# A change to a kernel

A Trainium2 kernel in raw Bass. Each change is traced through the code before it is run; then its result is given, and at the end why.

## The inputs

From the reference program:

~~~python
kernel_name = 'mk_decoder_postln_d1_seqx_r4_5c2a32'
~~~

The reference program's inputs, by name, type and shape:

~~~text
x: float32 [16, 112, 256]
ctx_2048: float32 [16, 375, 512]
mask_BxS2_if0: int32 [16, 375]
L0_attn_W_in: float32 [1024, 256]
L0_attn_conv_w: float32 [512, 4]
L0_attn_conv_b: float32 [512]
L0_attn_log_dt: float32 [512]
L0_attn_log_A_real: float32 [512, 8]
L0_attn_A_imag: float32 [512, 8]
L0_attn_C_re: float32 [512, 8]
L0_attn_C_im: float32 [512, 8]
L0_attn_D: float32 [512]
L0_attn_W_out: float32 [256, 512]
L0_xattn_W_in: float32 [256, 256]
L0_xattn_b_in: float32 [256]
L0_xattn_g_res: float32 [256]
L0_xattn_g_init: float32 [512]
L0_ffn_Wr: float32 [8, 256]
L0_ffn_br: float32 [8]
L0_ffn_W1: float32 [8, 1024, 256]
L0_ffn_b1: float32 [8, 1024]
L0_ffn_W2: float32 [8, 256, 1024]
L0_ffn_b2: float32 [8, 256]
~~~

## The kernel

This version passes the check below. Parts that the changes do not touch are left out, as marked.

~~~python
from contextlib import ExitStack
import math
import numpy as np
import concourse.bass as bass
from concourse import mybir
F32 = mybir.dt.float32
BF16 = mybir.dt.bfloat16
I32 = mybir.dt.int32
ALU = mybir.AluOpType
ACT = mybir.ActivationFunctionType
AX_X = mybir.AxisListType.X
NB, L, D = 16, 112, 256
H, MODES, TAPS = 512, 8, 4
C, PATCHES = 512, 375
NE, FF = 8, 1024
T = NB * L
P = 128
HT = H // P
DT = D // P
FT = FF // P
NC = 4
CB = NB // NC
CW = CB * L
NFFT = 2 * L
PT, PP = 3, 125
LO, LA = 16, L // 16
TILES = (T - NE) // P + NE
TPE = -(-T // P)
EPS = 1e-5
EPS_R = EPS * EPS / (1 + EPS)
LOGP = -0.001
DECAY = -math.log(-math.expm1(LOGP))
BCOEF = math.exp(LOGP)
MAGIC = 1.5 * 2.0 ** 23
# ... lines 35 to 40 left out
        full = np.zeros((P, a.shape[1]), np.float32)
# ... lines 42 to 44 left out
    put("iota", np.tile(np.arange(P), (P, 1)))
# ... lines 46 to 51 left out
    put("low_reset", np.tile((np.arange(LO) > 0).astype(float), (P, NB)))
# ... lines 53 to 84 left out
def need(engine, semaphore, value):
    if not (isinstance(value, int) and value <= 0):
        engine.wait_ge(semaphore, value)
def decoder_layer(nc, ins, out):
# ... lines 89 to 91 left out
    with ExitStack() as ctx:
        def sb(name, shape, dt=F32):
            return ctx.enter_context(nc.sbuf_tensor(name, shape, dt))
        def sem(name):
            return ctx.enter_context(nc.semaphore(name))
        x2_rows = nc.dram_tensor("x2_rows", (T + 1, D), F32, kind="Internal").ap()
        ps = ctx.enter_context(nc.psum_tensor("ps", [P, 8, 512], F32))
        class Region:
            def __init__(self, tensor, words):
                self.tensor, self.words, self.used = tensor, words, 0
            def cut(self, words, rows=P):
                self.used += words
                assert self.used <= self.words, (self.used, self.words)
                return self.tensor[0:rows, self.used - words:self.used]
        consts = sb("consts", [P, n_const])
        n_early = at["eps"][1]
        def const(name, rows=P):
            a, b = at[name]
            return consts[0:rows, a:b]
        ident = const("ident")
# ... lines 112 to 114 left out
        w_x = sb("w_x", [P, DT, D])
        g_res = sb("g_res", [P, DT])
        w_r = sb("w_r", [P, DT, NE])
        b_r = sb("b_r", [L, NE])
        g_init = sb("g_init", [L, D])
        b1 = sb("b1", [P, NE * FT])
        logits = sb("logits", [L, NB * NE])
        w1_flat = sb("w1", [P, NE * DT * FF])
        w1 = w1_flat[:, :].rearrange("p (e k f) -> p e k f", e=NE, k=DT)
# ... lines 124 to 128 left out
        n_prod = LA * LO * 2 * MODES
        k_prods = [w1_flat[:, 0:n_prod], w1_flat[:, n_prod:2 * n_prod], r.cut(n_prod)]
        assert 2 * n_prod <= 5 * nm
        k_tmp = r.cut(HT * LA * MODES).rearrange("p (h a m) -> p h a m", h=HT, a=LA)
        modes_a = r.cut(HT * LA * 2 * MODES).rearrange("p (h a m) -> p h a m", h=HT, a=LA)
        modes_c = r.cut(HT * LO * 2 * MODES).rearrange("p (h c m) -> p h c m", h=HT, c=LO)
        cplx = r.cut(HT * LA * MODES * 2).rearrange("p (s h a m) -> p s h a m", s=2, h=HT, a=LA)
        kern = r.cut(HT * L).rearrange("p (h l) -> p h l", h=HT)
        kern_t = r.cut(H, L)
        log_dt, dt, d_skip = r.cut(HT), r.cut(HT), r.cut(HT)
        ssm = r.cut(4 * HT * MODES).rearrange("p (s m) -> p s m", s=4)
# ... lines 140 to 164 stand in the diff
        w2 = w2_flat[:, :].rearrange("p (e m d) -> p e m d", e=NE, m=FT)
        r = Region(w2_flat, NE * FT * D)
        x_time = r.cut(NB * H, L).rearrange("p (b h) -> p b h", b=NB)
        hid_t = r.cut(DT * T).rearrange("p (k t) -> p k t", k=DT)
        w_in = r.cut(DT * 2 * H).rearrange("p (k h) -> p k h", k=DT)
        w_out = r.cut(HT * D).rearrange("p (k d) -> p k d", k=HT)
        spec = r.cut(3 * H, L).rearrange("p (s h) -> p s h", s=3)
        shared = sb("shared", [P, 2048])
# ... lines 173 to 199 stand in the diff
        rows_t = two(D)
        y_sum, y_row = two(D), two(D)
        rows = r.cut(4 * D).rearrange("p (r n) -> p r n", r=4)
        w1_now_at = [r.used]
        r.cut(DT * FF)
        w1_now_at.append(r.used)
# ... lines 206 to 223 left out
        loaded = {k: sem("loaded_" + k) for k in (
            "consts_early", "consts", "ssm", "w_in_x", "w_in_z", "conv", "w_out", "lens", "small", "b2", "w1", "w2", "pad")}
        hid_loaded = [sem(f"hid_loaded{c}") for c in range(NC)]
        digit_step, pick_set, at_ps, mark_set, at_set = (
            sem(s) for s in ("digit_step", "pick_set", "at_ps", "mark_set", "at_set"))
        ones_set, tri_set = sem("ones_set"), sem("tri_set")
        b_step, ends_ps, ends_sb, hits_set, count_ps = (
            sem(s) for s in ("b_step", "ends_ps", "ends_sb", "hits_set", "count_ps"))
        plug_set, fall_step, decay_set, decay_kept = (
            sem(s) for s in ("plug_set", "fall_step", "decay_set", "decay_kept"))
        k_exp, k_pool, k_phase, k_recip, k_sin, k_prod_set, k_sum = (
            sem(s) for s in ("k_exp", "k_pool", "k_phase", "k_recip", "k_sin", "k_prod_set", "k_sum"))
        kern_ps, kern_sb, spec_ps, spec_set = (sem(s) for s in ("kern_ps", "kern_sb", "spec_ps", "spec_set"))
        in_ps, acc_set, tap_set, conv_done, act_x, xt_ps, xt_set = (
            sem(s) for s in ("in_ps", "acc_set", "tap_set", "conv_done", "act_x", "xt_ps", "xt_set"))
        dft_ps, prod_set, y_set, z_ps, z_set, idft_ps, gate_set, out_ps = (
            sem(s) for s in ("dft_ps", "prod_set", "y_set", "z_ps", "z_set", "idft_ps", "gate_set", "out_ps"))
        x_loaded = [sem(f"x_loaded{q}") for q in range(2)]
        c_loaded = [sem(f"c_loaded{q}") for q in range(2)]
        pre_set, bn1_set, mv1_set, nr1_step, r1_set, x1r_set, x1_set = (
# ... lines 244 to 249 stand in the diff
            sem(s) for s in ("bn2_set", "mv2_set", "nr2_step", "r2_set", "x2_set"))
        x2_stored = [sem(f"x2_stored{q}") for q in range(2)]
        x2t_ps, x2t_set, logit_ps, logit_set = (
            sem(s) for s in ("x2t_ps", "x2t_set", "logit_ps", "logit_set"))
        r_step, one_hot_set, rank_ps, experts_set, pad_set = (
            sem(s) for s in ("r_step", "one_hot_set", "rank_ps", "experts_set", "pad_set"))
        place_set, in_tile_set, parts_set, token_ps, token_set = (
            sem(s) for s in ("place_set", "in_tile_set", "parts_set", "token_ps", "token_set"))
        rows_loaded = [sem(f"rows_loaded{q}") for q in range(4)]
        rows_out = [sem(f"rows_out{q}") for q in range(4)]
        rt_ps, rt_set, w1_now_set, ht_ps, ht_set, f_ps = (
            sem(s) for s in ("rt_ps", "rt_set", "w1_now_set", "ht_ps", "ht_set", "f_ps"))
# ... lines 262 to 270 left out
        def seq(pair, q, lag):
            par, half = (q - lag) % 2, pair + (q - lag) // 2
            b = 2 * half + par
            if isinstance(b, int) and not 0 <= b < NB:
                return None, par, half
            return b, par, half
# ... lines 277 to 299 left out
        def tile_of(group, q, lag, tiles):
            place, g = (q - lag) % F_UNROLL, group + (q - lag) // F_UNROLL
            i = F_UNROLL * g + place
            if isinstance(i, int) and not 0 <= i < tiles:
                return None, place, g
            return i, place, g
        def apart(engine, *waits):
            waits = [(s, v if isinstance(v, int) else engine.snap(v)) for s, v in waits]
            if not all(isinstance(v, int) for _, v in waits):
                engine.wait_ge(loaded["consts"], 16)
# ... lines 310 to 315 stand in the diff
            sp.dma_start(lens, ins["lens"]).then_inc(loaded["lens"], 16)
            sp.dma_start(consts[:, 0:n_early], ins["consts"][:, 0:n_early]).then_inc(loaded["consts_early"], 16)
            sp.dma_start(w_in[:, :, 0:H], ins["w_in"][:, :, 0:H]).then_inc(loaded["w_in_x"], 16)
            def load_hid(c):
                sp.dma_start(hid_t[:, :, c * CW:(c + 1) * CW], ins["x_t"][:, :, c * CW:(c + 1) * CW])\
                  .then_inc(hid_loaded[c], 16)
# ... lines 322 to 331 stand in the diff
                              (u[L:L + 1, 0, :], "b_x"), (u[L:L + 1, 1, :], "b_x"),
                              (decay[L:L + 1, :], "one_row")):
                sp.dma_start(dst, ins[name]).then_inc(loaded["small"], 16)
            sp.dma_start(b_r[:, :], ins["b_r"].to_broadcast([L, NE])).then_inc(loaded["small"], 16)
# ... lines 336 to 341 stand in the diff
                if b is not None:
                    sp.wait_ge(x2_set, b + 1)
                    sp.dma_start(x2_rows[bass.ds(b * L, L), :], x2[:, par, :]).then_inc(x2_stored[par], 16)
                b, par, half = seq(pair, q, 1)
                if b is not None:
# ... lines 347 to 352 stand in the diff
                need(sp, u_set, b - 1)
                need(sp, sq_set, b - 1)
                sp.dma_start(ctx_sb[:, par, :], ins["ctx"][b, :, :]).then_inc(c_loaded[par], 16)
                need(sp, pre_set, b - 1)
                sp.dma_start(x_res[:, par, :], ins["x"][b, :, :]).then_inc(x_loaded[par], 16)
                if isinstance(b, int) and b == 0:
                    sp.wait_ge(spec_set, HT)
                    sp.wait_ge(xt_ps, HT * NC)
# ... lines 361 to 367 stand in the diff
            sp.wait_ge(cross_ps, NB)
            sp.dma_start(shared[:, :], ins["b2"].to_broadcast([P, NE * D])).then_inc(loaded["b2"], 16)
            for e in range(NE // 2, NE):
                if e == NE - 1:
                    sp.wait_ge(rows_loaded[0], 16)
                sp.dma_start(w2[:, e, :, :], ins["w2"][:, e, :, :]).then_inc(loaded["w2"], 16)
        @block.gpsimd
        def _(pool):
# ... lines 376 to 378 left out
            g.memset(small_b, 1.0).then_inc(one_set, 1)
            pool.wait_ge(loaded["consts_early"], 16)
            g.tensor_copy(pick, ident[0:LA, 0:LA].unsqueeze(2).to_broadcast([LA, LA, L])).then_inc(pick_set, 1)
            g.tensor_scalar(below, const("iota", LA)[:, 0:LA].unsqueeze(2).to_broadcast([LA, LA, L]),
                            const("part", LA), None, ALU.is_gt).then_inc(pick_set, 1)
# ... lines 384 to 457 left out
            a_r, a_i = modes_a[:, :, :, 0:MODES], modes_a[:, :, :, MODES:2 * MODES]
            mul(a_r, cplx[:, 0], cr)
            mul(k_tmp, cplx[:, 1], ci)
            sub(a_r, a_r, k_tmp)
            mul(a_i, cplx[:, 0], ci)
            mul(k_tmp, cplx[:, 1], cr)
# ... lines 464 to 487 stand in the diff
                    need(pool, idft_ps, b)
                    g.tensor_tensor(y_spec[:, 0, :], prod[:, 0, :], prod[:, 1, :], ALU.subtract)
                    g.tensor_tensor(y_spec[:, 1, :], prod[:, 2, :], prod[:, 3, :], ALU.add).then_inc(y_set, 1)
                b, par, half = seq(pair, q, 2)
                if b is not None:
# ... lines 493 to 495 left out
                    g.tensor_tensor(ve[par][:, 0:2], var.to_broadcast([L, 2]), const("eps", L), ALU.add).then_inc(nr1_step, 1)
                    pool.wait_ge(nr1_step, 2 * b + 1)
                    g.tensor_tensor(n_[:, 0:2], ve[par][:, 0:2], m_half.to_broadcast([L, 2]), ALU.pow).then_inc(nr1_step, 1)
                    apart(pool, (nr1_step, 2 * b + 2))
                    g.tensor_scalar(n_[:, 2:4], n_[:, 0:2], mean, -1.0, ALU.mult, ALU.mult).then_inc(r1_set, 1)
                b, par, half = seq(pair, q, 3)
# ... lines 502 to 558 left out
        def _(act):
# ... lines 560 to 569 left out
            def a_step(c, h):
                unit = HT * c + h
                par = h % 2
                act.wait_ge(in_ps, unit + 1)
                need(act, act_x, unit - 1)
                a.activation(conv_acc[:, par, :], ps[:, h, 0:CW], ACT.Copy, scale=conv_w[:, h, TAPS - 1:TAPS])\
                 .then_inc(acc_set, 1)
            def a_silu(unit, h):
                par = h % 2
                act.wait_ge(conv_done, unit + 1)
                need(act, xt_ps, unit - 1)
                a.activation(conv_x[:, par, :], conv_acc[:, par, :], ACT.Silu, bias=conv_b[:, h:h + 1])\
                 .then_inc(act_x, 1)
            def a_move(c, h):
                unit = HT * c + h
                act.wait_ge(xt_ps, unit + 1)
# ... lines 586 to 588 left out
            def a_unit(c, h):
                before = (c, h - 1) if h else (c - 1, HT - 1)
                if not (isinstance(c, int) and before[0] < 0):
                    a_silu(HT * c + h - 1, (h - 1) % HT)
                if not (isinstance(c, int) and (c, h) == (NC - 1, HT - 1)):
                    a_step(*((c, h + 1) if h < HT - 1 else (c + 1, 0)))
# ... lines 595 to 628 stand in the diff
                    act.wait_ge(r1_set, b + 1)
                    need(act, x1t_ps, b - 1)
                    need(act, sum2_set, b - 1)
                    a.activation(x1_r[:, par, :], x1_pre[:, par, :], ACT.Identity, scale=nr[0][par][:, 1:2],
                                 bias=nr[0][par][:, 3:4]).then_inc(x1r_set, 1)
                    a.activation(x1[:, par, :], x1_pre[:, par, :], ACT.Identity, scale=nr[0][par][:, 0:1],
                                 bias=nr[0][par][:, 2:3]).then_inc(x1_set, 1)
                b, par, half = seq(pair, q, 4)
                if b is not None:
# ... lines 638 to 640 left out
                    a.activation(x2[:, par, :], x2_sum[:, par, :], ACT.Identity, scale=nr[1][par][:, 0:1],
                                 bias=nr[1][par][:, 1:2]).then_inc(x2_set, 1)
                b, par, half = seq(pair, q, 1)
                if b is not None:
                    if isinstance(b, int) and b == 0:
                        act.wait_ge(one_set, 1)
                    act.wait_ge(c_loaded[par], 16 * (half + 1))
                    need(act, cs_set, half)
# ... lines 649 to 682 stand in the diff
                if i is not None:
                    move_rows(i, place)
                i, place, gr = tile_of(group, q, 0, tiles)
                par = place % 2
                if i is not None:
                    e = act.value_load(tile_expert[0:1, bass.ds(i, 1)], min_val=0, max_val=NE - 1)
                    act.wait_ge(ht_ps, i + 1)
                    need(act, f_ps, i - 1)
                    for m in range(FT):
                        last = a.activation(h_t[:, par, m * P:(m + 1) * P],
                                            ps[:, 2 * par + m // 4, (m % 4) * P:(m % 4 + 1) * P], ACT.Relu,
                                            bias=b1[:, bass.ds(e * FT + m, 1)])
# ... lines 695 to 701 left out
            a.activation(token_parts[:, :, 1, :], in_tile, ACT.Copy, scale=const("part", L)).then_inc(parts_set, 1)
# ... lines 703 to 706 left out
        def _(dve):
# ... lines 708 to 730 left out
            phase(v.tensor_tensor(
                theta[:, 0:nm].rearrange("p (h l m) -> p h l m", h=HT, l=NLAG),
                const("lags").unsqueeze(1).unsqueeze(3).to_broadcast([P, HT, NLAG, MODES]),
                km[:, 2, :].rearrange("p (h m) -> p h m", h=HT).unsqueeze(2).to_broadcast([P, HT, NLAG, MODES]),
                ALU.mult))
            phase(v.tensor_scalar(theta[:, nm:2 * nm], theta[:, 0:nm], 0.25, None, ALU.add))
# ... lines 737 to 755 stand in the diff
                dve.wait_ge(acc_set, unit + 1)
                acc = conv_acc[:, par, :].rearrange("p (b t) -> p b t", b=CB)
                raw = ps[:, h, 0:CW].rearrange("p (b t) -> p b t", b=CB)
                for back in range(1, TAPS):
                    tap = TAPS - 1 - back
                    ins_ = v.scalar_tensor_tensor(acc[:, :, back:L], raw[:, :, 0:L - back],
                                                  conv_w[:, h, tap:tap + 1], acc[:, :, back:L],
                                                  ALU.mult, ALU.add)
                    if back < TAPS - 1:
                        ins_.then_inc(tap_set, 1)
                        dve.wait_ge(tap_set, (TAPS - 2) * unit + back)
                    else:
                        ins_.then_inc(conv_done, 1)
            dve.wait_ge(loaded["conv"], 48)
# ... lines 770 to 790 stand in the diff
            def step(pair, q):
                b, par, half = seq(pair, q, 0)
                if b is not None:
                    dve.wait_ge(dft_ps, b + 1)
                    dve.wait_ge(spec_set, HT)
                    need(dve, y_set, b)
# ... lines 797 to 814 stand in the diff
                    dve.wait_ge(out_ps, b + 1)
                    dve.wait_ge(x_loaded[par], 16 * (half + 1))
                    need(dve, x1_set, b - 1)
                    v.tensor_tensor(x1_pre[:, par, :], ps[0:L, 4, 0:D], x_res[:, par, :], ALU.add).then_inc(pre_set, 1)
# ... lines 819 to 822 left out
                b, par, half = seq(pair, q, 3)
                if b is not None:
                    dve.wait_ge(cross_ps, b + 1)
# ... lines 826 to 828 left out
                    v.tensor_tensor(s2, ps[0:L, 6, 0:D], x1[:, par, :], ALU.add).then_inc(sum2_set, 1)
                    dve.wait_ge(sum2_set, b + 1)
                    v.bn_stats(bn[1], s2).then_inc(bn2_set, 1)
                    apart(dve, (bn2_set, b + 1), (r2_set, b - 1))
                    v.bn_aggr(mv[1][par], bn[1]).then_inc(mv2_set, 1)
                b, par, half = seq(pair, q, 4)
                if b is not None:
# ... lines 836 to 848 stand in the diff
                     .then_inc(decay_set, 1)
            b_steps(dve, step)
            done = 0
# ... lines 852 to 857 left out
            dve.wait_ge(x2t_set, NB)
# ... lines 859 to 949 left out
        def _(pe):
# ... lines 951 to 953 left out
            for k in range(PT):
                last = m.transpose(ps[0:PP, 6, k * NB:(k + 1) * NB], ends[:, 2, k * PP:(k + 1) * PP],
                                   ident[0:NB, 0:NB])
            last.then_inc(ends_ps, 1)
            def a_in(c, h):
                unit = HT * c + h
                need(pe, conv_done, unit - HT + 1)
                for k in range(DT):
                    last_ = m.matmul(ps[:, h, 0:CW], w_in[:, k, h * P:(h + 1) * P],
                                     hid_t[:, k, bass.ds(c * CW, CW)], start=(k == 0), stop=(k == DT - 1))
                last_.then_inc(in_ps, 1)
            def a_turn(unit, h):
                pe.wait_ge(act_x, unit + 1)
                need(pe, xt_set, unit - 1)
                for b in range(CB):
                    last_ = m.transpose(ps[0:L, 4 + h % 2, b * P:(b + 1) * P],
                                        conv_x[:, h % 2, b * L:(b + 1) * L], ident)
                last_.then_inc(xt_ps, 1)
            def a_unit(c, h):
                a_in(c, h)
                a_turn(HT * c + h - 2, (h - 2) % HT)
            pe.wait_ge(loaded["w_in_x"], 16)
# ... lines 976 to 1002 stand in the diff
            a_turn(HT * NC - 1, HT - 1)
            pe.wait_ge(xt_set, HT * NC)
            def transform(pair, q):
                b, par, half = seq(pair, q, 0)
                if b is not None:
                    need(pe, prod_set, b)
# ... lines 1009 to 1052 stand in the diff
                    need(pe, gate_set, b)
                    for h in range(HT):
                        for s, name in enumerate(("g_re", "g_im")):
                            last_ = m.matmul(ps[:, 3, h * L:(h + 1) * L], y_spec[:, s, h * P:(h + 1) * P],
                                             const(name, L), start=(s == 0), stop=(s == 1))
                    last_.then_inc(idft_ps, 1)
                b, par, half = seq(pair, q, 3)
                if b is not None:
                    pe.wait_ge(x1r_set, b + 1)
                    need(pe, x1t_set, b)
                    for k in range(DT):
                        last_ = m.transpose(ps[:, 5, k * L:(k + 1) * L], x1_r[:, par, k * P:(k + 1) * P],
                                            ident[0:L, 0:L])
                    last_.then_inc(x1t_ps, 1)
# ... lines 1067 to 1072 stand in the diff
                                         start=(h == 0), stop=(h == HT - 1))
                    last_.then_inc(out_ps, 1)
                b, par, half = seq(pair, q, 4)
                if b is not None:
                    pe.wait_ge(x2_set, b + 1)
                    need(pe, x2t_set, b)
                    need(pe, logit_set, b)
                    for k in range(DT):
                        last_ = m.transpose(ps[:, 7, k * L:(k + 1) * L], x2[:, par, k * P:(k + 1) * P],
                                            ident[0:L, 0:L])
                    last_.then_inc(x2t_ps, 1)
# ... lines 1084 to 1090 stand in the diff
                                 start=(k == 0), stop=False)
                    pe.wait_ge(u_set, b + 1)
                    pe.wait_ge(decay_kept, b + 1)
                    m.matmul(ps[0:L, 6, 0:D], decay_b[:, par, :], u[:, par, :], start=False, stop=True)\
                     .then_inc(cross_ps, 1)
                b, par, half = seq(pair, q, 4)
                if b is not None:
                    pe.wait_ge(x2t_set, b + 1)
                    for k in range(DT):
                        last_ = m.matmul(ps[0:L, 7, 256:256 + NE], x2_t[:, par, k * L:(k + 1) * L], w_r[:, k, :],
# ... lines 1101 to 1109 left out
            for b in range(NB):
                pe.wait_ge(place_set, b + 1)
                for part in range(2):
                    last = m.matmul(ps[:, 2, 0:TILES], in_place[:, b, :], token_parts[:, b, part, :],
# ... lines 1114 to 1188 left out
    arrays, ins = {}, {}
# ... lines 1190 to 1192 left out
        ins[name] = nc.dram_tensor(f"in_{name}", x.shape, _mybir.dt.from_np(x.dtype), kind="ExternalInput").ap()
# ... lines 1194 to 1197 left out
~~~

## The check

Each version is built for the chip and then run in the instruction-level simulator with its race detector on. The run must end, and the outputs must be finite and agree with the reference within bounds. A version can fail by a data race, a semaphore race, a deadlock, NaN or inf, wrong values, a read of memory that it has not written, or a refusal by the build. The simulator fills memory that was never written with NaN and refuses most reads of bytes that still belong to an earlier tile. The race detector takes semaphore waits and drains, with what follows from them, as order. Queue order serves between TensorE's matmuls and transposes, except in the row-tile case below; on another engine it does not order a compute instruction's write after an earlier compute instruction's read, whatever the distance. It also counts as data races, when nothing orders them, two engines on one PSUM bank and 32-partition quadrant, reads included; two matmuls from different row tiles of one tiling mode into one bank and quadrant; and two Pool instructions in which different Q7 cores both read or both write the same 16 partitions, the cores being counted from each operand's start partition. A wait on an engine's compute instruction covers its earlier compute instructions. Most reads of SBUF or PSUM bytes last written under another tensor's name are refused, padding included.

## Change 1, to the kernel above

~~~diff
--- before.py
+++ after.py
@@ -140,25 +140,18 @@
         km = r.cut(24 * HT * MODES).rearrange("p (s m) -> p s m", s=24)
         conv_w = r.cut(HT * TAPS).rearrange("p (h w) -> p h w", h=HT)
         conv_b = r.cut(HT)
-        conv_acc = r.cut(2 * CW).rearrange("p (r n) -> p r n", r=2)
         conv_x = r.cut(2 * CW).rearrange("p (r n) -> p r n", r=2)
         hits_at = r.used
         r.cut(5 * PATCHES)
-        q = Region(sb("digits", [P, 1848]), 1848)
-        digits = q.cut(2 * PT * NB, PP).rearrange("p (s n) -> p s n", s=2)
-        hit_hi = q.cut(PT * NB * 8 // 2, PP).bitcast(BF16).rearrange("p (n a) -> p n a", a=8)
-        hit_lo = q.cut(PT * NB * LO // 2, PP).bitcast(BF16).rearrange("p (n c) -> p n c", c=LO)
-        pick = q.cut(LA * L // 2, LA).bitcast(BF16).rearrange("p (a s) -> p a s", a=LA)
-        below = q.cut(LA * L // 2, LA).bitcast(BF16).rearrange("p (a s) -> p a s", a=LA)
-        marks = q.cut(NB * LO, LA)
-        ends_at = q.cut(NB * LO // 2, LA).bitcast(BF16)
+        k_prods.append(w1_flat[:, hits_at:hits_at + n_prod])
         lens = w1_flat[0:NB, hits_at:hits_at + PATCHES].bitcast(I32)
         ends = w1_flat[0:NB, hits_at + PATCHES:hits_at + 5 * PATCHES].rearrange("b (s n) -> b s n", s=4)
         assert hits_at >= 3 * DT * FF
         ends_t = r.cut(PT * NB, PP)
         pad_row = r.cut(D, 1)
         assert r.used >= 3 * DT * FF
-        k_prods.append(r.cut(n_prod))
+        z_late = NE * DT * FF - 2 * CB * HT * L
+        assert r.used <= z_late
         fall = k_prods[3][0:L, 0:T]
         dt_count, recip_count, mag_count = [], [], []
         w2_flat = sb("w2", [P, NE * FT * D])
@@ -173,27 +166,41 @@
         plug = shared[0:L, 0:T]
         decay = shared[0:L + 1, 0:T]
         b2 = shared[:, :].rearrange("p (e d) -> p e d", e=NE)
-        N_B = 10960
+        N_B = 14544
         stage_b = sb("stage_b", [P, N_B])
         r = Region(stage_b, N_B)
         def two(words, rows=P):
             return r.cut(2 * words, rows).rearrange("p (r n) -> p r n", r=2)
+        z_parts = [r.cut(2 * CB * HT * L), w1_flat[:, z_late:NE * DT * FF]]
+        conv_acc = r.cut(2 * CW).rearrange("p (r n) -> p r n", r=2)
+        def z_chunk(c):
+            return z_parts[c // 2][:, c % 2 * CB * HT * L:(c % 2 + 1) * CB * HT * L]\
+                .rearrange("p (b h t) -> p b h t", b=CB, h=HT)
         prod = r.cut(4 * H, L).rearrange("p (s h) -> p s h", s=4)
         y_spec = r.cut(2 * H, L).rearrange("p (s h) -> p s h", s=2)
-        z_act, gated = two(HT * L), two(HT * L)
+        gated = two(HT * L)
         x_res, x1, x2_sum, x2, ctx_sb = two(D, L), two(D, L), two(D, L), two(D, L), two(C, L)
+        late = r.used
         x1_pre, x1_r = two(D, L), two(D, L)
         x1_t, x2_t = two(DT * L), two(DT * L)
         u = two(D, L + 1)
         decay_b = two(L, L + 1)
         ctx_sq = r.cut(C // 2, L).bitcast(BF16)
         small_b = r.cut(80, L + 1)
+        q = Region(stage_b[:, late:late + 1848], 1848)
+        digits = q.cut(2 * PT * NB, PP).rearrange("p (s n) -> p s n", s=2)
+        hit_hi = q.cut(PT * NB * 8 // 2, PP).bitcast(BF16).rearrange("p (n a) -> p n a", a=8)
+        hit_lo = q.cut(PT * NB * LO // 2, PP).bitcast(BF16).rearrange("p (n c) -> p n c", c=LO)
+        pick = q.cut(LA * L // 2, LA).bitcast(BF16).rearrange("p (a s) -> p a s", a=LA)
+        below = q.cut(LA * L // 2, LA).bitcast(BF16).rearrange("p (a s) -> p a s", a=LA)
+        marks = q.cut(NB * LO, LA)
+        ends_at = q.cut(NB * LO // 2, LA).bitcast(BF16)
         bn = [small_b[0:L, 0:6], small_b[0:L, 6:12]]
         mv = [[small_b[0:L, 12 + 4 * n + 2 * q:14 + 4 * n + 2 * q] for q in range(2)] for n in range(2)]
         nr = [[small_b[0:L, 20 + 8 * n + 4 * q:24 + 8 * n + 4 * q] for q in range(2)] for n in range(2)]
         cs = small_b[0:L, 36:38]
         cs_eps = small_b[0:L, 38:40]
-        rr = small_b[:, 44:46]
+        rr = [small_b[:, 60 + 2 * n:62 + 2 * n] for n in range(2)]
         ve = [small_b[0:L, 46 + 4 * q:49 + 4 * q] for q in range(2)]
         r = Region(stage_b, N_B)
         h_t = two(FF)
@@ -244,6 +251,7 @@
             sem(s) for s in ("pre_set", "bn1_set", "mv1_set", "nr1_step", "r1_set", "x1r_set", "x1_set"))
         sq_set, cs_step, cs_set, u_set, one_set = (
             sem(s) for s in ("sq_set", "cs_step", "cs_set", "u_set", "one_set"))
+        gains_set = sem("gains_set")
         x1t_ps, x1t_set, cross_ps, sum2_set = (
             sem(s) for s in ("x1t_ps", "x1t_set", "cross_ps", "sum2_set"))
         bn2_set, mv2_set, nr2_step, r2_set, x2_set = (
@@ -310,6 +318,12 @@
             for s, v in waits:
                 need(engine, s, v)
         K_PHASE = 4
+        UNITS = HT * NC
+        Z_EARLY, Z_TAIL = 2, 9
+        def count_bank(n):
+            return 5 - n // 2 % 2
+        def z_bank(unit):
+            return 6 + unit % 2
         block = ctx.enter_context(nc.Block())
         @block.sync
         def _(sp):
@@ -322,10 +336,10 @@
             load_hid(0)
             for dst, name in ((conv_w, "conv_w"), (conv_b, "conv_b"), (d_skip, "d_skip")):
                 sp.dma_start(dst, ins[name]).then_inc(loaded["conv"], 16)
+            sp.dma_start(w_in[:, :, H:2 * H], ins["w_in"][:, :, H:2 * H]).then_inc(loaded["w_in_z"], 16)
             for c in range(1, NC):
                 load_hid(c)
             sp.dma_start(consts[:, n_early:], ins["consts"][:, n_early:]).then_inc(loaded["consts"], 16)
-            sp.dma_start(w_in[:, :, H:2 * H], ins["w_in"][:, :, H:2 * H]).then_inc(loaded["w_in_z"], 16)
             sp.dma_start(w_out, ins["w_out"]).then_inc(loaded["w_out"], 16)
             for dst, name in ((w_x[:, :, :], "w_x"), (g_res[:, :], "g_res"), (w_r[:, :, :], "w_r"),
                               (b1[:, :], "b1"),
@@ -336,6 +350,9 @@
             sp.dma_start(g_init[:, :], ins["g_init"].to_broadcast([L, D])).then_inc(loaded["small"], 16)
             sp.wait_ge(pad_set, 1)
             sp.dma_start(x2_rows[T:T + 1, :], pad_row).then_inc(loaded["pad"], 16)
+            def load_w1(n, gates):
+                need(sp, gate_set, gates)
+                sp.dma_start(w1[:, n // 2, n % 2, :], ins["w1"][:, n // 2, n % 2, :]).then_inc(loaded["w1"], 16)
             w2_pieces = ins["w2"].rearrange("p e m d -> p (e m d)")
             def step(pair, q):
                 b, par, half = seq(pair, q, 4)
@@ -347,6 +364,8 @@
                     sp.wait_ge(dft_ps, b + 1)
                     sp.dma_start(w2_flat[:, bass.ds(b * H, H)], w2_pieces[:, bass.ds(b * H, H)])\
                       .then_inc(loaded["w2"], 16)
+                if b is not None and b + 1 in (14, 15, 16):
+                    load_w1(b, 2 * (b - 6))
                 b, par, half = seq(pair, q, 0)
                 if b is None:
                     return
@@ -361,7 +380,8 @@
                     sp.wait_ge(loaded["pad"], 16)
                 if b >= PRO:
                     sp.wait_ge(decay_set, 1)
-                sp.dma_start(w1[:, half, par, :], ins["w1"][:, half, par, :]).then_inc(loaded["w1"], 16)
+                if b <= 12:
+                    load_w1(b, 10 if b == 12 else 0)
             b_steps(sp, step)
             sp.wait_ge(out_ps, NB)
             sp.wait_ge(gate_set, NB)
@@ -464,24 +484,30 @@
             add(a_i, a_i, k_tmp)
             scale(a_i, a_i, -1.0)
             for h in range(HT):
-                for a in range(LA):
-                    last = g.tensor_tensor(
-                        k_prods[h][:, a * LO * 2 * MODES:(a + 1) * LO * 2 * MODES].rearrange("p (c m) -> p c m", c=LO),
-                        modes_c[:, h], modes_a[:, h, a].unsqueeze(1).to_broadcast([P, LO, 2 * MODES]), ALU.mult)
-                last.then_inc(k_prod_set, 1)
+                if h == HT - 1:
+                    pool.wait_ge(ends_sb, 1)
+                g.tensor_tensor(k_prods[h].rearrange("p (a c m) -> p a c m", a=LA, c=LO),
+                                modes_c[:, h].unsqueeze(1).to_broadcast([P, LA, LO, 2 * MODES]),
+                                modes_a[:, h].unsqueeze(2).to_broadcast([P, LA, LO, 2 * MODES]), ALU.mult)\
+                 .then_inc(k_prod_set, 1)
             m_half = const("m_half", L)
             pool.wait_ge(loaded["consts"], 16)
             g.tensor_copy(tri16[:, :], const("earlier", L)).then_inc(tri_set, 1)
             g.tensor_copy(iota16[:, :], const("iota", L)).then_inc(tri_set, 1)
+            pool.wait_ge(loaded["small"], 16 * 9)
+            for k in range(DT):
+                g.tensor_scalar(w_x[:, k, :], w_x[:, k, :], g_res[:, k:k + 1], (1 + EPS) ** -0.5, ALU.mult, ALU.mult)\
+                 .then_inc(gains_set, 1)
+            g.tensor_scalar(g_init[:, :], g_init[:, :], BCOEF, 0.0, ALU.mult, ALU.add).then_inc(gains_set, 1)
             pool.wait_ge(one_set, 1)
             def step(pair, q):
                 b, par, half = seq(pair, q, 1)
                 if b is not None and par == 1:
                     pool.wait_ge(sq_set, b + 1)
-                    need(pool, decay_kept, b - 1)
+                    need(pool, decay_kept, b - 3)
                     g.tensor_tensor(cs_eps, cs, const("eps", L)[:, 0:1].to_broadcast([L, 2]), ALU.add).then_inc(cs_step, 1)
                     pool.wait_ge(cs_step, half + 1)
-                    g.tensor_tensor(rr[0:L, :], cs_eps, m_half.to_broadcast([L, 2]), ALU.pow).then_inc(cs_set, 1)
+                    g.tensor_tensor(rr[half % 2][0:L, :], cs_eps, m_half.to_broadcast([L, 2]), ALU.pow).then_inc(cs_set, 1)
                 b, par, half = seq(pair, q, 0)
                 if b is not None:
                     pool.wait_ge(prod_set, b + 1)
@@ -595,34 +621,42 @@
                 before2 = (c, h - 2) if h >= 2 else (c - 1, h + HT - 2)
                 if not (isinstance(c, int) and before2[0] < 0):
                     a_move(*before2)
+            def a_gate(unit):
+                act.wait_ge(z_ps, unit + 1)
+                a.activation(z_chunk(unit // HT)[:, :, unit % HT, :],
+                             ps[:, z_bank(unit), 0:CW].rearrange("p (b t) -> p b t", b=CB), ACT.Silu).then_inc(z_set, 1)
+            def a_kernel(h):
+                tile = slice(h * P, (h + 1) * P)
+                act.wait_ge(kern_ps, h + 1)
+                a.activation(kern_t[:, tile], ps[0:L, 0, tile], ACT.Copy).then_inc(kern_sb, 1)
+            def a_spectrum(h):
+                tile = slice(h * P, (h + 1) * P)
+                act.wait_ge(spec_ps, h + 1)
+                a.activation(spec[:, :, tile], ps[0:L, 1:4, tile], ACT.Copy).then_inc(spec_set, 1)
+            plug_at = plug.rearrange("p (b a c) -> p a b c", b=NB, a=LA)
+            def a_plug(n):
+                act.wait_ge(count_ps, n // 2 + 1)
+                a.activation(plug_at[:, n], ps[0:L, count_bank(n), n % 2 * NB * LO:(n % 2 + 1) * NB * LO]
+                             .rearrange("p (b c) -> p b c", b=NB), ACT.Relu, bias=const("m_one", L)).then_inc(plug_set, 1)
             act.wait_ge(loaded["conv"], 48)
             a_step(0, 0)
-            for h in range(HT):
-                a_unit(0, h)
-                if h == 0:
+            for unit in range(UNITS):
+                a_unit(unit // HT, unit % HT)
+                if unit == 0:
                     act.wait_ge(k_phase, K_PHASE)
                     a.activation(theta, theta, ACT.Sin, scale=TWO_PI_BELOW).then_inc(k_sin, 1)
-                if h == 1:
-                    act.wait_ge(count_ps, 1)
-                    plug_at = plug.rearrange("p (b a c) -> p a b c", b=NB, a=LA)
-                    for n in range(LA):
-                        a.activation(plug_at[:, n], ps[0:L, 4 + n // 2, n % 2 * NB * LO:(n % 2 + 1) * NB * LO]
-                                     .rearrange("p (b c) -> p b c", b=NB), ACT.Relu, bias=const("m_one", L))\
-                         .then_inc(plug_set, 1)
-            with act.Fori(1, NC - 1) as c:
-                for h in range(HT):
-                    a_unit(c, h)
-            for h in range(HT):
-                a_unit(NC - 1, h)
-            a_silu(HT * NC - 1, HT - 1)
+                if 0 < unit <= Z_EARLY:
+                    a_gate(unit - 1)
+            a_silu(UNITS - 1, HT - 1)
             a_move(NC - 1, HT - 2)
             a_move(NC - 1, HT - 1)
+            a_gate(2)
+            a_gate(3)
             for h in range(HT):
-                tile = slice(h * P, (h + 1) * P)
-                act.wait_ge(kern_ps, h + 1)
-                a.activation(kern_t[:, tile], ps[0:L, 4, tile], ACT.Copy).then_inc(kern_sb, 1)
-                act.wait_ge(spec_ps, h + 1)
-                a.activation(spec[:, :, tile], ps[0:L, 5:8, tile], ACT.Copy).then_inc(spec_set, 1)
+                a_kernel(h)
+                a_gate(4 + h)
+                a_spectrum(h)
+            a_gate(8)
             def step(pair, q):
                 b, par, half = seq(pair, q, 3)
                 if b is not None:
@@ -649,34 +683,42 @@
                     need(act, sq_set, b)
                     a.activation(ctx_sq, ctx_sb[:, par, :], ACT.Square, scale=C ** -0.5, accum_out=cs[:, par:par + 1])\
                      .then_inc(sq_set, 1)
-                b, par, half = seq(pair, q, 2)
+                b, par, half = seq(pair, q, 3)
                 if b is not None:
                     act.wait_ge(decay_set, 1)
                     act.wait_ge(cs_set, half + 1)
                     need(act, cross_ps, b - 1)
-                    a.activation(decay_b[:, par, :], decay[:, bass.ds(b * L, L)], ACT.Copy, scale=rr[:, par:par + 1])\
-                     .then_inc(decay_kept, 1)
-                b, par, half = seq(pair, q, 0)
-                if b is not None:
-                    act.wait_ge(z_ps, b + 1)
-                    need(act, gate_set, b - 1)
-                    a.activation(z_act[:, par, :], ps[:, 2, 0:HT * L], ACT.Silu).then_inc(z_set, 1)
-                b, par, half = seq(pair, q, 3)
-                if b is not None:
-                    act.wait_ge(x1t_ps, b + 1)
-                    need(act, cross_ps, b - 1)
-                    a.activation(x1_t[:, par, :], ps[:, 5, 0:DT * L], ACT.Copy).then_inc(x1t_set, 1)
-                b, par, half = seq(pair, q, 4)
-                if b is not None:
-                    act.wait_ge(x2t_ps, b + 1)
-                    need(act, logit_ps, b - 1)
-                    a.activation(x2_t[:, par, :], ps[:, 7, 0:DT * L], ACT.Copy).then_inc(x2t_set, 1)
-                if isinstance(pair, int) and (pair, q) == (0, 0):
+                    a.activation(decay_b[:, par, :], decay[:, bass.ds(b * L, L)], ACT.Copy,
+                                 scale=rr[half % 2][:, par:par + 1]).then_inc(decay_kept, 1)
+                if (pair, q) == (0, 0):
+                    a_gate(9)
+                    a_gate(10)
+                if (pair, q) == (0, 1):
+                    a_gate(11)
+                    a_gate(12)
+                    for n in range(4):
+                        a_plug(n)
+                    a_gate(13)
+                if (pair, q) == (1, 0):
+                    a_gate(14)
+                    for n in range(4, LA):
+                        a_plug(n)
+                    a_gate(15)
                     act.wait_ge(k_sum, 2 * HT)
                     act.wait_ge(plug_set, LA)
                     a.activation(fall, plug, ACT.Relu, bias=const("m_part", L)).then_inc(fall_step, 1)
                     act.wait_ge(fall_step, 1)
                     a.activation(fall, fall, ACT.Exp, scale=-DECAY).then_inc(fall_step, 1)
+                b, par, half = seq(pair, q, 3)
+                if b is not None:
+                    act.wait_ge(x1t_ps, b + 1)
+                    need(act, cross_ps, b - 1)
+                    a.activation(x1_t[:, par, :], ps[:, 5, 0:DT * L], ACT.Copy).then_inc(x1t_set, 1)
+                b, par, half = seq(pair, q, 4)
+                if b is not None:
+                    act.wait_ge(x2t_ps, b + 1)
+                    need(act, logit_ps, b - 1)
+                    a.activation(x2_t[:, par, :], ps[:, 7, 0:DT * L], ACT.Copy).then_inc(x2t_set, 1)
             b_steps(act, step)
             def f_step(group, q, tiles=TILES):
                 i, place, gr = tile_of(group, q, -1, tiles)
@@ -737,19 +779,6 @@
             phase(v.tensor_scalar(turns, theta, MAGIC, MAGIC, ALU.add, ALU.subtract))
             v.tensor_tensor(theta, theta, turns, ALU.subtract).then_inc(k_phase, 1)
             assert done + 1 == K_PHASE
-            dve.wait_ge(ends_sb, 1)
-            hi, lo = digits[:, 0, :], digits[:, 1, :]
-            v.tensor_scalar(hi, ends_t, 1 / LO, 0.5 / LO - 0.5, ALU.mult, ALU.add).then_inc(digit_step, 1)
-            dve.wait_ge(digit_step, 1)
-            v.tensor_scalar(hi, hi, MAGIC, MAGIC, ALU.add, ALU.subtract).then_inc(digit_step, 1)
-            dve.wait_ge(digit_step, 2)
-            v.scalar_tensor_tensor(lo, hi, -float(LO), ends_t, ALU.mult, ALU.add).then_inc(digit_step, 1)
-            dve.wait_ge(digit_step, 3)
-            n_ends = PT * NB
-            for o, digit, base in ((hit_hi[:, :, 0:LA], hi, LA), (hit_lo, lo, LO)):
-                v.tensor_tensor(o, const("iota", PP)[:, 0:base].unsqueeze(1).to_broadcast([PP, n_ends, base]),
-                                digit.unsqueeze(2).to_broadcast([PP, n_ends, base]), ALU.is_equal)\
-                 .then_inc(hits_set, 1)
             def a_step(c, h):
                 unit = HT * c + h
                 par = h % 2
@@ -770,21 +799,27 @@
             dve.wait_ge(k_pool, recip_count[0])
             v.reciprocal(km[:, 5, :], km[:, 5, :]).then_inc(k_recip, 1)
             v.reciprocal(km[:, 6, :], km[:, 6, :]).then_inc(k_recip, 1)
-            dve.wait_ge(at_ps, 1)
-            v.tensor_scalar(marks, ps[0:LA, 6, 0:NB * LO], 1.0, None, ALU.min).then_inc(mark_set, 1)
-            dve.wait_ge(mark_set, 1)
-            v.tensor_tensor_scan(ends_at, const("low_reset", LA), marks, 0.0, ALU.mult, ALU.add).then_inc(at_set, 1)
-            for h in range(HT):
-                a_step(0, h)
-            with dve.Fori(1, NC) as c:
-                for h in range(HT):
-                    a_step(c, h)
+            for unit in range(UNITS):
+                a_step(unit // HT, unit % HT)
             for h in range(HT):
                 dve.wait_ge(k_prod_set, h + 1)
                 v.tensor_reduce(kern[:, h, :], k_prods[h].rearrange("p (l m) -> p l m", m=2 * MODES), AX_X, ALU.add)\
                  .then_inc(k_sum, 1)
                 dve.wait_ge(k_sum, 2 * h + 1)
                 v.tensor_tensor(kern[:, h, 0:1], kern[:, h, 0:1], d_skip[:, h:h + 1], ALU.add).then_inc(k_sum, 1)
+            dve.wait_ge(ends_sb, 1)
+            hi, lo = digits[:, 0, :], digits[:, 1, :]
+            v.tensor_scalar(hi, ends_t, 1 / LO, 0.5 / LO - 0.5, ALU.mult, ALU.add).then_inc(digit_step, 1)
+            dve.wait_ge(digit_step, 1)
+            v.tensor_scalar(hi, hi, MAGIC, MAGIC, ALU.add, ALU.subtract).then_inc(digit_step, 1)
+            dve.wait_ge(digit_step, 2)
+            v.scalar_tensor_tensor(lo, hi, -float(LO), ends_t, ALU.mult, ALU.add).then_inc(digit_step, 1)
+            dve.wait_ge(digit_step, 3)
+            n_ends = PT * NB
+            for o, digit, base in ((hit_hi[:, :, 0:LA], hi, LA), (hit_lo, lo, LO)):
+                v.tensor_tensor(o, const("iota", PP)[:, 0:base].unsqueeze(1).to_broadcast([PP, n_ends, base]),
+                                digit.unsqueeze(2).to_broadcast([PP, n_ends, base]), ALU.is_equal)\
+                 .then_inc(hits_set, 1)
             dve.wait_ge(loaded["consts"], 16)
             def normalize(o, src, m, rs):
                 return v.tensor_scalar(o, src, m, rs, ALU.subtract, ALU.mult)
@@ -797,18 +832,23 @@
                     for n, (x_part, k_part) in enumerate(((0, 0), (1, 1), (0, 1), (1, 2))):
                         last = v.tensor_tensor(prod[:, n, :], ps[0:L, x_part, :], spec[:, k_part, :], ALU.mult)
                     last.then_inc(prod_set, 1)
+                if (pair, q) == (0, 0):
+                    dve.wait_ge(at_ps, 1)
+                    v.tensor_scalar(marks, ps[0:LA, 4, 0:NB * LO], 1.0, None, ALU.min).then_inc(mark_set, 1)
+                    dve.wait_ge(mark_set, 1)
+                    v.tensor_tensor_scan(ends_at, const("low_reset", LA), marks, 0.0, ALU.mult, ALU.add).then_inc(at_set, 1)
                 b, par, half = seq(pair, q, 2)
                 if b is not None:
                     dve.wait_ge(c_loaded[par], 16 * (half + 1))
-                    dve.wait_ge(b_step, 6 + DT + 1)
+                    dve.wait_ge(gains_set, DT + 1)
                     need(dve, cross_ps, b - 1)
                     v.tensor_tensor(u[0:L, par, :], ctx_sb[:, par, 0:D], g_init[:, :], ALU.mult).then_inc(u_set, 1)
                 b, par, half = seq(pair, q, 1)
                 if b is not None:
                     dve.wait_ge(idft_ps, b + 1)
-                    dve.wait_ge(z_set, b + 1)
+                    dve.wait_ge(z_set, HT * (b // CB + 1))
                     need(dve, out_ps, b - 1)
-                    v.tensor_tensor(gated[:, par, :], ps[:, 3, 0:HT * L], z_act[:, par, :], ALU.mult)\
+                    v.tensor_tensor(gated[:, par, :], ps[:, 3, 0:HT * L], z_chunk(b // CB)[:, b % CB].rearrange("p h t -> p (h t)"), ALU.mult)\
                      .then_inc(gate_set, 1)
                 b, par, half = seq(pair, q, 2)
                 if b is not None:
@@ -836,13 +876,7 @@
                     dve.wait_ge(logit_ps, b + 1)
                     v.tensor_tensor(logits[:, bass.ds(b * NE, NE)], ps[0:L, 7, 256:256 + NE], b_r[:, :],
                                     ALU.add).then_inc(logit_set, 1)
-                if isinstance(pair, int) and (pair, q) == (0, 0):
-                    dve.wait_ge(loaded["small"], 16 * 9)
-                    for k in range(DT):
-                        v.tensor_scalar(w_x[:, k, :], w_x[:, k, :], g_res[:, k:k + 1], (1 + EPS) ** -0.5, ALU.mult, ALU.mult)\
-                         .then_inc(b_step, 1)
-                    v.tensor_scalar(g_init[:, :], g_init[:, :], BCOEF, None, ALU.mult).then_inc(b_step, 1)
-                if isinstance(pair, int) and (pair, q) == (0, 1):
+                if (pair, q) == (1, 0):
                     dve.wait_ge(fall_step, 2)
                     dve.wait_ge(plug_set, LA)
                     v.scalar_tensor_tensor(plug, plug, const("part", L), fall, ALU.is_ge, ALU.mult)\
@@ -976,27 +1010,40 @@
             pe.wait_ge(hid_loaded[0], 16)
             for h in range(HT):
                 a_in(0, h)
-            pe.wait_ge(hits_set, 2)
-            for b in range(NB):
-                for k in range(PT):
-                    last = m.matmul(ps[0:LA, 6, b * LO:(b + 1) * LO], hit_hi[:, k * NB + b, 0:LA], hit_lo[:, k * NB + b, :],
-                                    start=(k == 0), stop=(k == PT - 1))
-            last.then_inc(at_ps, 1)
-            pe.wait_ge(at_set, 1)
-            pe.wait_ge(pick_set, 2)
+            def a_gate(unit):
+                need(pe, z_set, unit - 1)
+                for k in range(DT):
+                    last_ = m.matmul(ps[:, z_bank(unit), 0:CW], w_in[:, k, H + unit % HT * P:H + (unit % HT + 1) * P],
+                                     hid_t[:, k, unit // HT * CW:(unit // HT + 1) * CW],
+                                     start=(k == 0), stop=(k == DT - 1))
+                last_.then_inc(z_ps, 1)
+            def marks_of():
+                pe.wait_ge(hits_set, 2)
+                for b in range(NB):
+                    for k in range(PT):
+                        last_ = m.matmul(ps[0:LA, 4, b * LO:(b + 1) * LO], hit_hi[:, k * NB + b, 0:LA],
+                                         hit_lo[:, k * NB + b, :], start=(k == 0), stop=(k == PT - 1))
+                last_.then_inc(at_ps, 1)
             full = ends_at.rearrange("p (b c) -> p b c", b=NB)[:, :, LO - 1:LO].to_broadcast([LA, NB, LO])
-            for a in range(LA):
-                o = ps[0:L, 4 + a // 2, a % 2 * NB * LO:(a % 2 + 1) * NB * LO]
-                last = m.matmul(o, pick[:, a, :], ends_at, start=True, stop=(a == 0))
-                if a > 0:
-                    last = m.matmul(o.rearrange("p (b c) -> p b c", b=NB), below[:, a, :], full, start=False, stop=True)
-            last.then_inc(count_ps, 1)
-            pe.wait_ge(plug_set, LA)
+            def counts(pair):
+                pe.wait_ge(at_set, 1)
+                pe.wait_ge(pick_set, 2)
+                need(pe, plug_set, 2 * (pair - 1))
+                for n in range(2 * pair, min(2 * pair + 2, LA)):
+                    o = ps[0:L, count_bank(n), n % 2 * NB * LO:(n % 2 + 1) * NB * LO]
+                    last_ = m.matmul(o, pick[:, n, :], ends_at, start=True, stop=(n == 0))
+                    if n > 0:
+                        last_ = m.matmul(o.rearrange("p (b c) -> p b c", b=NB), below[:, n, :], full, start=False,
+                                         stop=True)
+                last_.then_inc(count_ps, 1)
+            pe.wait_ge(loaded["w_in_z"], 16)
+            pe.wait_ge(ends_sb, 1)
+            for n in range(Z_EARLY):
+                a_gate(n)
             a_turn(0, 0)
             a_turn(1, 1)
             for c in range(1, NC):
                 pe.wait_ge(hid_loaded[c], 16)
-            with pe.Fori(1, NC) as c:
                 for h in range(HT):
                     a_unit(c, h)
             a_turn(HT * NC - 2, HT - 2)
@@ -1009,44 +1056,47 @@
                     m.matmul(ps[0:L, 0, :], const("f_re", L), x_time[:, b, :], start=True, stop=True)
                     m.matmul(ps[0:L, 1, :], const("f_im", L), x_time[:, b, :], start=True, stop=True)\
                      .then_inc(dft_ps, 1)
-            def gate_input(pair, q):
-                b, par, half = seq(pair, q, 0)
-                if b is not None:
-                    need(pe, z_set, b)
-                    for h in range(HT):
-                        for k in range(DT):
-                            last_ = m.matmul(ps[:, 2, h * L:(h + 1) * L], w_in[:, k, H + h * P:H + (h + 1) * P],
-                                             hid_t[:, k, bass.ds(b * L, L)], start=(k == 0), stop=(k == DT - 1))
-                    last_.then_inc(z_ps, 1)
             def turn_kernel(h):
                 pe.wait_ge(k_sum, 2 * (h + 1))
-                m.transpose(ps[0:L, 4, h * P:(h + 1) * P], kern[:, h, :], ident).then_inc(kern_ps, 1)
+                m.transpose(ps[0:L, 0, h * P:(h + 1) * P], kern[:, h, :], ident).then_inc(kern_ps, 1)
             def kernel_spectrum(h):
                 tile = slice(h * P, (h + 1) * P)
                 pe.wait_ge(kern_sb, h + 1)
                 need(pe, spec_set, h)
                 for s, name in enumerate(("f_re", "f_im0", "f_d")):
-                    last = m.matmul(ps[0:L, 5 + s, tile], const(name, L), kern_t[:, tile], start=True, stop=True)
+                    last = m.matmul(ps[0:L, 1 + s, tile], const(name, L), kern_t[:, tile], start=True, stop=True)
                 last.then_inc(spec_ps, 1)
-            pe.wait_ge(loaded["w_in_z"], 16)
             pe.wait_ge(loaded["consts"], 16)
+            a_gate(2)
+            a_gate(3)
             turn_kernel(0)
-            transform(0, 0)
-            kernel_spectrum(0)
-            turn_kernel(1)
-            gate_input(0, 0)
-            for h in range(1, HT):
+            for h in range(HT):
+                a_gate(4 + h)
                 kernel_spectrum(h)
                 if h < HT - 1:
                     turn_kernel(h + 1)
+            a_gate(8)
             pe.wait_ge(spec_set, HT)
+            transform(0, 0)
+            a_gate(9)
+            marks_of()
+            a_gate(10)
             pe.wait_ge(loaded["w_out"], 16)
             pe.wait_ge(loaded["small"], 16 * 9)
             def step(pair, q):
-                if not (isinstance(pair, int) and (pair, q) == (0, 0)):
-                    for part in ((gate_input, transform) if isinstance(pair, int) and (pair, q) == (0, 1)
-                                 else (transform, gate_input)):
-                        part(pair, q)
+                if (pair, q) != (0, 0):
+                    transform(pair, q)
+                if (pair, q) == (0, 1):
+                    a_gate(11)
+                    a_gate(12)
+                    counts(0)
+                    counts(1)
+                    a_gate(13)
+                if (pair, q) == (1, 0):
+                    a_gate(14)
+                    counts(2)
+                    counts(3)
+                    a_gate(15)
                 b, par, half = seq(pair, q, 1)
                 if b is not None:
                     pe.wait_ge(y_set, b + 1)
@@ -1067,6 +1117,8 @@
                 b, par, half = seq(pair, q, 2)
                 if b is not None:
                     pe.wait_ge(gate_set, b + 1)
+                    if b == 0:
+                        pe.wait_ge(plug_set, LA)
                     need(pe, pre_set, b)
                     for h in range(HT):
                         last_ = m.matmul(ps[0:L, 4, 0:D], gated[:, par, h * L:(h + 1) * L], w_out[:, h, :],
@@ -1084,7 +1136,8 @@
                 b, par, half = seq(pair, q, 3)
                 if b is not None:
                     pe.wait_ge(x1t_set, b + 1)
-                    pe.wait_ge(b_step, 6 + DT + 1)
+                    pe.wait_ge(gains_set, DT + 1)
+                    pe.wait_ge(z_set, UNITS)
                     need(pe, sum2_set, b)
                     for k in range(DT):
                         m.matmul(ps[0:L, 6, 0:D], x1_t[:, par, k * L:(k + 1) * L], w_x[:, k, :],
~~~

### Trace

**Step 1. The hunks in order.**
- Layout: `conv_acc` leaves `w1_flat`. The digit buffers leave their own tensor. `k_prods[3]` now aliases `lens`/`ends` at `hits_at`. `z_late` marks the last 3584 words of `w1_flat`.
- `stage_b`: `N_B` is 14544, `z_parts` and `conv_acc` are cut, the digit buffers alias `late`, and `rr` is doubled.
- New semaphore `gains_set`, and new `count_bank`, `z_bank`.
- SP: the second half of `w_in` loads earlier. `load_w1` takes a `gate_set` threshold, and pieces 13 to 15 move to the lag-1 block.
- Pool: one product instruction per `h`, gains moved here, `rr` alternates.
- ACT: gates by unit, plug in pieces, decay at lag 3.
- DVE: digits after the kernel sums, gating from `z_chunk`, decay at (1, 0).
- PE: gate matmuls in banks 6/7, counts in 4/5, kernel in 0 to 3.

**Step 2. Space and aliases in `stage_b`.** The cuts are 3584, 896 (4480), 2048 (6528), 1024 (7552), 896 (8448), four of 512 (10496) and 1024, giving `late` = 11520. Then come 512, 512, 448, 448, 512, 224, 256 and 80, which end at 14512, inside 14544. The whole SBUF sum cannot be formed because several tensors are left out. The digit buffers use 96+192+384+392+392+256+128 = 1840 of 1848 words, so they overlap `x1_pre`, `x1_r`, `x1_t` and part of `x2_t`, but not `u` at relative 1920, whose last row is loaded early.

Can `x1_pre` land on `hit_hi` while PE reads it? DVE writes it after `dve.wait_ge(out_ps, b + 1)`. The first `out_ps` follows `marks_of` and all counts on PE, and `pe.wait_ge(plug_set, LA)` precedes that matmul. The later writes of `x1_r`, `x1_t` and `x2_t` descend from it. No collision here.

**Step 3. `k_prods[3]` over `ends`.** Pool writes 1792 words from `hits_at`, where `lens` and `ends` occupy 1875. `pool.wait_ge(ends_sb, 1)` stands before the write, and `ends_sb` follows the transposes that read `ends`. `ends_t` lies beyond the 1875 words, so the later digit code still reads it intact. The product index is (a, c, m) with `modes_c` broadcast over a and `modes_a` over c, which are the old values. Three free dimensions on a `tensor_tensor` already occur in the `theta` multiply.

**Step 4. `rr`, `cs_eps`.** At half k, b = 2k+1, and Pool needs `decay_kept` ≥ 2k−2. That covers every read of the `rr` slot made for half k−2. Is the rewrite of `cs_eps` ordered after the previous `pow` read? Pool waits `sq_set` ≥ 2k+2. ACT's squares of half k wait `need(act, cs_set, half)`, that is k, which the earlier `pow` increments. The order holds.

**Step 5. PSUM.** Bank 6 holds the transposed ends until `ends_sb`, and PE waits for that before `a_gate(0)`. Units alternate 6, 7. `need(pe, z_set, unit - 1)` frees the bank used two units back: unit 2 needs `z_set` 1, unit 15 needs 14. Bank 6 is given to the cross product only after `pe.wait_ge(z_set, UNITS)`.

Counts: n = 0,1 use bank 5, 2,3 use bank 4, 4,5 use 5, and 6 uses 4. `counts(2)` needs `plug_set` 2 and `counts(3)` needs 4. ACT does plug 0 to 3 at (0, 1), between gates 12 and 13. PE issues counts 0 and 1 between the same gates, so neither side waits on something behind itself. The kernel transposes in bank 0 advance only after `kern_sb`, and the spectrum in banks 1 to 3 only after `spec_set`.

**Step 6. Decay chain.** ACT at (1, 0) writes `fall` after `plug_set` 7. DVE then makes `decay` in (1, 0), and ACT first waits `decay_set` at lag 3, in (1, 1). No cycle appears.

**Step 7. The late w1 pieces.** `z_late` = 16384 − 3584 = 12800. Each batch takes 448 words: b = 8 at 12800, 9 at 13248, 10 at 13696, 11 at 14144, 12 at 14592, 13 at 15040, 14 at 15488, 15 at 15936. Piece n covers 1024n to 1024n+1023.
- Piece 12, 12288 to 13311, needs b = 8, 9 consumed, that is `gate_set` 10. The code gives `10 if b == 12`.
- Piece 13, 13312 to 14335, needs 12.
- Piece 14, to 15359, needs 14.
- Piece 15, to 16383, needs 16.

The new lines are `if b is not None and b + 1 in (14, 15, 16):` and `load_w1(b, 2 * (b - 6))`, after the block whose b is `seq(pair, q, 1)`. No other assignment of b comes between. The trips are:
- b = 13: piece 13, waits `gate_set` ≥ 14.
- b = 14: piece 14, waits ≥ 16.
- b = 15: piece 15, waits ≥ 18.

So no piece overwrites unread gate data. Can each threshold be reached?

**Step 8. Supply of `gate_set`.** The one printed increment is `.then_inc(gate_set, 1)` on the `gated` multiply, once for each b in 0 to 15, so the total is 16. The line after the steps, `sp.wait_ge(gate_set, NB)`, waits for 16 as the full count. `need` issues a plain `wait_ge` for any positive integer, so 18 is not clamped.

**Step 9. The trip with 16.** With b = 14 in step 15, SP stands at `gate_set` ≥ 16 before it issues the context and x loads for batch 15. The gate of batch 15 is in DVE step 16. It needs `idft_ps` 16, `z_set` and `out_ps` 14, and the u of batch 14, whose context is already loaded. PE's inverse transform of 15 is at lag 1, near the front of its step 16. None of the printed waits needs batch 15's x or context. So this wait looks slow but passable.

**Step 10. The trip with 18.** In step 16 SP has b = 15 and waits for `gate_set` ≥ 18. After the gate of batch 15 the count is 16, and nothing more adds to it. SP never issues piece 15, nor the stores of `x2` that stand in later steps (lag 4: batches 13, 14, 15), nor the b2 and w2 loads. Work waiting on `x2_stored` or the sixteenth `loaded["w1"]` cannot finish either. The block does not end.

**Step 11. Remaining places.** The gains on Pool follow `loaded["small"]` 144 and their readers wait `gains_set` 3 (DT + 1). `b // CB` and `b + 1 in (...)` want integer b; `b_steps` is left out, and `if b >= PRO` in the unchanged code compares b in the same manner. The expert phase's reuse of `stage_b` is largely left out.

**Step 12. Weighing.** The aliases and banks that could be traced are ordered. The wait for 18 on a semaphore that stops at 16 is certain on every schedule, since it depends on counts alone. The forecast is a hang with SP blocked in its seventeenth step.

Verdict before the run: it deadlocks (chance of passing: 4 in 100).

### Result

The version deadlocked.

~~~text
DeadlockException: Deadlock detected!
simulate(): machine quiescent with 8 timeline(s) still parked — deadlock:
  The program has branches, so an instruction said to be still to come may never run.
  Core 0: SP is stuck at I-240 (DMACopy, kernel.py:355): gate_set (Sem157) is 16 and must be >= 18. Everything found on this core that adds to it has run; DVE I-3278 (TensorTensor, kernel.py:851) is the last in program order.
  Core 0: PE is stuck at I-5199 (EventSemaphore, just before kernel.py:1133): x2_set (Sem184) is 15 and must be >= 16. ACT I-1639 (Activation, kernel.py:675) would add 1, but ACT is stuck at it.
  Core 0: DVE is stuck at I-3335 (TensorTensor, kernel.py:877): logit_ps (Sem189) is 15 and must be >= 16. PE I-5204 (Matmult, kernel.py:1153) would add 1, but comes 4 instructions after I-5199, where PE is stuck.
  Core 0: PL is stuck at I-698 (TensorTensor, kernel.py:539): in_tile_set (Sem197) is 0 and must be >= 1. DVE I-3380 (TensorTensor, kernel.py:930) would add 1, but comes 23 instructions after I-3335, where DVE is stuck.
  Core 0: ACT is stuck at I-1639 (Activation, kernel.py:675): x2_stored1 (Sem186) is 96 and must be >= 112. SP I-242 (DMACopy, kernel.py:361) would add 16, but comes 1 instruction after I-240, where SP is stuck; 1 more instruction would add to it.
~~~

## Trying a fix

Steps 7, 8 and 10 found it: SP stands at `gate_set` 16 of 18 because `load_w1(b, 2 * (b - 6))` asks one step of two too many. Pieces 13, 14 and 15 need 12, 14 and 16, hence `b - 7`. ACT, PE, DVE and PL only follow SP.

~~~diff
--- before.py
+++ after.py
@@ -366,5 +366,5 @@
                       .then_inc(loaded["w2"], 16)
                 if b is not None and b + 1 in (14, 15, 16):
-                    load_w1(b, 2 * (b - 6))
+                    load_w1(b, 2 * (b - 7))
                 b, par, half = seq(pair, q, 0)
                 if b is None:
~~~

The thresholds become 12, 14 and 16, exactly the gate reads that each piece overwrites, and 16 is reachable: the gate of batch 15 needs nothing that SP issues after this wait. Every piece is still loaded once. The space total is unchanged. The remaining risk is the expert phase, which the hang hid: its reuse of `stage_b` under the new layout is largely left out. That risk is modest, so a pass is likely. Chance of passing: 85 in 100.

The patched version passed the check.

The run confirms that the last trip's wait can now be met and that the expert phase, hidden by the hang, passes with the new `stage_b` layout; the patched version was not run on a chip. The patch cures the fault: it keeps the guard on the gate data, adds no order beyond the reads each piece overwrites, and gives up no part of the change. No other printed place shows the same slip.

## Why change 1 failed

The deciding rule is arithmetic from the code: a wait above a semaphore's final count never ends. The hang page of the Trainium skill lists unsatisfiable semaphore waits as a cause of hangs, so a chip would hang too (not run). Before the change these lines needed no such wait: `z_act` lay in `stage_b`, so no gate data stood under the late pieces of `w1`, and SP loaded them without counting `gate_set`.

The trace in hindsight. The forecast was right. Steps 8 and 10 decided it: sixteen increments of `gate_set` against a wait for 18 at b = 15.

The first result bears out step 9, since SP passed the wait for 16, and step 10's list of unissued stores, batches 13 to 15, with `x2_stored1` at 96. Steps 3 and 5 rested on the increment of `ends_sb`, which is left out, and step 11 on `b_steps`. The patched version keeps the aliases and bank choices traced in steps 2 to 6, so the check accepts them; that says nothing of a chip.

To carry over. When a change makes a load wait on another engine's count, evaluate the threshold at the last trip and compare it with the total number of increments, as well as with the count that frees the bytes being overwritten.
